# Start-up overlap: layer-norm scratch moved within the arena, first rotary/norm work issued ahead of the remaining modulation, weight loads reordered on the sync queue

A Trainium2 kernel in raw Bass, reviewed for correctness before it was run.

## The reference

~~~python
import numpy as np
import jax
import jax.numpy as jnp
def _softmax(x, axis=-1):
    return jax.nn.softmax(x, axis=axis)
def _gelu(x):
    return jax.nn.gelu(x, approximate=True)
def _silu(x):
    return jax.nn.silu(x)
def _sigmoid(x):
    return jax.nn.sigmoid(x)
def _layernorm(x, axis=-1, eps=1e-05):
    m = jnp.mean(x, axis=axis, keepdims=True)
    v = jnp.var(x, axis=axis, keepdims=True)
    return (x - m) / jnp.sqrt(v + eps)
def _scatter_add(tgt, idx, src, axis=0):
    return tgt.at[idx].add(src)
def _segment_sum(src, seg, n):
    return jax.ops.segment_sum(src, seg, n)
kernel_name = 'mk_adaln_d1_jaxref_r8_ec1303'
def setup_inputs(seed: int=0):
    np.random.seed(seed)
    _w = jnp.asarray
    def _L0_attn_setup():
        import jax, jax.numpy as jnp
        import numpy as np
        import math
        N_HEAD = 8
        def _rope(x):
            D = x.shape[-1]
            S = x.shape[-2]
            inv_freq = 1.0 / 10000.0 ** (jnp.arange(0, D, 2, dtype=jnp.float32) / D)
            t = jnp.arange(S, dtype=jnp.float32)
            freqs = jnp.repeat(t[:, None] * inv_freq[None, :], 2, axis=-1)
            cos = jnp.cos(freqs).astype(x.dtype)
            sin = jnp.sin(freqs).astype(x.dtype)
            xp = x.reshape(*x.shape[:-1], D // 2, 2)
            rot = jnp.stack((-xp[..., 1], xp[..., 0]), axis=-1).reshape(x.shape)
            return x * cos + rot * sin
        def _row_linear(x, Wo):
            B, S, P = x.shape
            E = Wo.shape[0]
            x = jnp.swapaxes(x, 1, 2).reshape(B, S, P)
            x = jnp.einsum('bsp,ep->bse', x, Wo)
            x = x.reshape(B, E, -1)
            return jnp.swapaxes(x, 1, 2)
        key = jax.random.key(seed)
        k0, k1, k2, k3, k4 = jax.random.split(key, 5)
        B, S, E, P = (4, 256, 128, 128)
        std = 1.0 / math.sqrt(E)
        return {'emb': jax.random.normal(k0, (B, S, E), dtype=jnp.float32), 'W1': jax.random.normal(k1, (P, E), dtype=jnp.float32) * std, 'W2': jax.random.normal(k2, (P, E), dtype=jnp.float32) * std, 'W3': jax.random.normal(k3, (P, E), dtype=jnp.float32) * std, 'Wo': jax.random.normal(k4, (E, P), dtype=jnp.float32) * std}
    _L0_attn_in = _L0_attn_setup()
    def _L0_ffn_setup():
        import jax, jax.numpy as jnp
        import numpy as np
        DIM = 128
        DEPTH = 6
        HEADS = 16
        DIM_HEAD = 64
        WINDOW = 32
        INNER = HEADS * DIM_HEAD
        DIM_INNER = int(DIM * 4 * 2 / 3)
        QK_SCALE = 8.0
        def shift_tokens(t):
            a, s = jnp.split(t, 2, -1)
            s = jnp.pad(s, ((0, 0), (1, 0), (0, 0)))[:, :-1]
            return jnp.concatenate([a, s], -1)
        def l2norm(t):
            return t / jnp.maximum(jnp.linalg.norm(t, axis=-1, keepdims=True), 1e-12)
        def rotate_half(x):
            x1, x2 = jnp.split(x, 2, -1)
            return jnp.concatenate([-x2, x1], -1)
        def rotary_tables(n):
            half = jnp.arange(0, DIM_HEAD, 2, dtype=jnp.float32)
            inv_freq = 1.0 / 10000.0 ** (half / DIM_HEAD)
            t = jnp.arange(n, dtype=jnp.float32)
            freqs = t[:, None] * inv_freq[None, :]
            freqs = jnp.concatenate([freqs, freqs], -1)
            base_scale = (half + 0.4 * DIM_HEAD) / (1.4 * DIM_HEAD)
            power = (t - n // 2) / (WINDOW // 2)
            scale = base_scale[None, :] ** power[:, None]
            scale = jnp.concatenate([scale, scale], -1)
            return (freqs, scale)
        def local_attention(q, k, v):
            b, h, n, d = q.shape
            w = WINDOW
            nw = n // w
            bq = q.reshape(b, h, nw, w, d)
            bk = k.reshape(b, h, nw, w, d)
            bv = v.reshape(b, h, nw, w, d)
            def look(t):
                p = jnp.pad(t, ((0, 0), (0, 0), (1, 0), (0, 0), (0, 0)))
                return jnp.concatenate([p[:, :, :nw], p[:, :, 1:]], axis=3)
            bk2, bv2 = (look(bk), look(bv))
            seq = jnp.arange(n).reshape(nw, w)
            seq_p = jnp.pad(seq, ((1, 0), (0, 0)), constant_values=-1)
            jt = jnp.concatenate([seq_p[:nw], seq_p[1:]], axis=1)
            it = seq[:, :, None]
            jb = jt[:, None, :]
            mask = (it < jb) | (it > jb + w) | (jb == -1)
            sim = jnp.einsum('bhwie,bhwje->bhwij', bq, bk2) * QK_SCALE
            sim = jnp.where(mask, -jnp.finfo(sim.dtype).max, sim)
            attn = jax.nn.softmax(sim, -1)
            out = jnp.einsum('bhwij,bhwje->bhwie', attn, bv2)
            return out.reshape(b, h, n, d)
        def attn_layer(x, Wqkv, qs, ksc, Wo):
            b, n, _ = x.shape
            qkv = x @ Wqkv
            q, k, v = jnp.split(qkv, 3, -1)
            sh = lambda t: t.reshape(b, n, HEADS, DIM_HEAD).transpose(0, 2, 1, 3)
            q, k, v = (sh(q), sh(k), sh(v))
            q = l2norm(q) * qs
            k = l2norm(k) * ksc
            freqs, scale = rotary_tables(n)
            cos, sin = (jnp.cos(freqs), jnp.sin(freqs))
            q = q * cos * scale + rotate_half(q) * sin * scale
            inv = 1.0 / scale
            k = k * cos * inv + rotate_half(k) * sin * inv
            out = local_attention(q, k, v)
            out = out.transpose(0, 2, 1, 3).reshape(b, n, INNER)
            return out @ Wo
        def ffn_layer(x, g, bln, W1, b1, W2, b2):
            mu = x.mean(-1, keepdims=True)
            var = ((x - mu) ** 2).mean(-1, keepdims=True)
            xn = (x - mu) / jnp.sqrt(var + 1e-05) * g + bln
            hg = xn @ W1 + b1
            a, gate = jnp.split(hg, 2, -1)
            return a * jax.nn.gelu(gate, approximate=False) @ W2 + b2
        key = jax.random.key(seed)
        ks = jax.random.split(key, 8)
        B, N = (2, 256)
        init = lambda k, shape: jax.random.normal(k, shape, jnp.float32) * 0.02
        return {'x': jax.random.normal(ks[0], (B, N, DIM), jnp.float32), 'Wqkv': init(ks[1], (DEPTH, DIM, 3 * INNER)), 'q_scale': jnp.ones((DEPTH, DIM_HEAD), jnp.float32), 'k_scale': jnp.ones((DEPTH, DIM_HEAD), jnp.float32), 'Wo': init(ks[2], (DEPTH, INNER, DIM)), 'ln_g': jnp.ones((DEPTH, DIM), jnp.float32), 'ln_b': jnp.zeros((DEPTH, DIM), jnp.float32), 'W1': init(ks[3], (DEPTH, DIM, 2 * DIM_INNER)), 'b1': jnp.zeros((DEPTH, 2 * DIM_INNER), jnp.float32), 'W2': init(ks[4], (DEPTH, DIM_INNER, DIM)), 'b2': jnp.zeros((DEPTH, DIM), jnp.float32)}
    _L0_ffn_in = _L0_ffn_setup()
    _L0_c = _w((lambda *s: np.random.randn(*s).astype(np.float32) * 0.05)(8, 128))
    _L0_wmod = _w((lambda *s: np.random.randn(*s).astype(np.float32) * 0.05)(128, 6 * 128) * 128 ** (-0.5))
    _d = {'L0_attn_emb': _L0_attn_in['emb'], 'L0_attn_W1': _L0_attn_in['W1'], 'L0_attn_W2': _L0_attn_in['W2'], 'L0_attn_W3': _L0_attn_in['W3'], 'L0_attn_Wo': _L0_attn_in['Wo'], 'L0_ffn_Wqkv': _L0_ffn_in['Wqkv'], 'L0_ffn_q_scale': _L0_ffn_in['q_scale'], 'L0_ffn_k_scale': _L0_ffn_in['k_scale'], 'L0_ffn_Wo': _L0_ffn_in['Wo'], 'L0_ffn_ln_g': _L0_ffn_in['ln_g'], 'L0_ffn_ln_b': _L0_ffn_in['ln_b'], 'L0_ffn_W1': _L0_ffn_in['W1'], 'L0_ffn_b1': _L0_ffn_in['b1'], 'L0_ffn_W2': _L0_ffn_in['W2'], 'L0_ffn_b2': _L0_ffn_in['b2'], 'L0_c': _L0_c, 'L0_wmod': _L0_wmod}
    _x0 = _d['L0_attn_emb']
    _d['L0_attn_emb'] = jax.random.normal(jax.random.fold_in(jax.random.key(seed), 1), (8, 256, 128), dtype=_x0.dtype)
    del _x0
    return _d
def reference(L0_attn_emb, L0_attn_W1, L0_attn_W2, L0_attn_W3, L0_attn_Wo, L0_ffn_Wqkv, L0_ffn_q_scale, L0_ffn_k_scale, L0_ffn_Wo, L0_ffn_ln_g, L0_ffn_ln_b, L0_ffn_W1, L0_ffn_b1, L0_ffn_W2, L0_ffn_b2, L0_c, L0_wmod):
    def _L0_attn_ref(emb, W1, W2, W3, Wo):
        import jax, jax.numpy as jnp
        import numpy as np
        import math
        N_HEAD = 8
        def _rope(x):
            D = x.shape[-1]
            S = x.shape[-2]
            inv_freq = 1.0 / 10000.0 ** (jnp.arange(0, D, 2, dtype=jnp.float32) / D)
            t = jnp.arange(S, dtype=jnp.float32)
            freqs = jnp.repeat(t[:, None] * inv_freq[None, :], 2, axis=-1)
            cos = jnp.cos(freqs).astype(x.dtype)
            sin = jnp.sin(freqs).astype(x.dtype)
            xp = x.reshape(*x.shape[:-1], D // 2, 2)
            rot = jnp.stack((-xp[..., 1], xp[..., 0]), axis=-1).reshape(x.shape)
            return x * cos + rot * sin
        def _row_linear(x, Wo):
            B, S, P = x.shape
            E = Wo.shape[0]
            x = jnp.swapaxes(x, 1, 2).reshape(B, S, P)
            x = jnp.einsum('bsp,ep->bse', x, Wo)
            x = x.reshape(B, E, -1)
            return jnp.swapaxes(x, 1, 2)
        B, S, E = emb.shape
        P = W1.shape[0]
        H = N_HEAD
        D = P // H
        q = jnp.einsum('bse,pe->bsp', emb, W1).reshape(B, H, S, D)
        k = jnp.einsum('bse,pe->bsp', emb, W2).reshape(B, H, S, D)
        v = jnp.einsum('bse,pe->bsp', emb, W3).reshape(B, H, S, D)
        q = _rope(q)
        k = _rope(k)
        scores = jnp.einsum('bhqd,bhkd->bhqk', q, k).astype(jnp.float32) / math.sqrt(H)
        attn = jax.nn.softmax(scores, axis=-1).astype(v.dtype)
        out = jnp.einsum('bhqk,bhkd->bhqd', attn, v)
        out = jnp.swapaxes(out, 1, 2).reshape(B, S, P)
        return _row_linear(out, Wo)
    def _L0_ffn_ref(x, Wqkv, q_scale, k_scale, Wo, ln_g, ln_b, W1, b1, W2, b2):
        import jax, jax.numpy as jnp
        import numpy as np
        DIM = 128
        DEPTH = 6
        HEADS = 16
        DIM_HEAD = 64
        WINDOW = 32
        INNER = HEADS * DIM_HEAD
        DIM_INNER = int(DIM * 4 * 2 / 3)
        QK_SCALE = 8.0
        def shift_tokens(t):
            a, s = jnp.split(t, 2, -1)
            s = jnp.pad(s, ((0, 0), (1, 0), (0, 0)))[:, :-1]
            return jnp.concatenate([a, s], -1)
        def l2norm(t):
            return t / jnp.maximum(jnp.linalg.norm(t, axis=-1, keepdims=True), 1e-12)
        def rotate_half(x):
            x1, x2 = jnp.split(x, 2, -1)
            return jnp.concatenate([-x2, x1], -1)
        def rotary_tables(n):
            half = jnp.arange(0, DIM_HEAD, 2, dtype=jnp.float32)
            inv_freq = 1.0 / 10000.0 ** (half / DIM_HEAD)
            t = jnp.arange(n, dtype=jnp.float32)
            freqs = t[:, None] * inv_freq[None, :]
            freqs = jnp.concatenate([freqs, freqs], -1)
            base_scale = (half + 0.4 * DIM_HEAD) / (1.4 * DIM_HEAD)
            power = (t - n // 2) / (WINDOW // 2)
            scale = base_scale[None, :] ** power[:, None]
            scale = jnp.concatenate([scale, scale], -1)
            return (freqs, scale)
        def local_attention(q, k, v):
            b, h, n, d = q.shape
            w = WINDOW
            nw = n // w
            bq = q.reshape(b, h, nw, w, d)
            bk = k.reshape(b, h, nw, w, d)
            bv = v.reshape(b, h, nw, w, d)
            def look(t):
                p = jnp.pad(t, ((0, 0), (0, 0), (1, 0), (0, 0), (0, 0)))
                return jnp.concatenate([p[:, :, :nw], p[:, :, 1:]], axis=3)
            bk2, bv2 = (look(bk), look(bv))
            seq = jnp.arange(n).reshape(nw, w)
            seq_p = jnp.pad(seq, ((1, 0), (0, 0)), constant_values=-1)
            jt = jnp.concatenate([seq_p[:nw], seq_p[1:]], axis=1)
            it = seq[:, :, None]
            jb = jt[:, None, :]
            mask = (it < jb) | (it > jb + w) | (jb == -1)
            sim = jnp.einsum('bhwie,bhwje->bhwij', bq, bk2) * QK_SCALE
            sim = jnp.where(mask, -jnp.finfo(sim.dtype).max, sim)
            attn = jax.nn.softmax(sim, -1)
            out = jnp.einsum('bhwij,bhwje->bhwie', attn, bv2)
            return out.reshape(b, h, n, d)
        def attn_layer(x, Wqkv, qs, ksc, Wo):
            b, n, _ = x.shape
            qkv = x @ Wqkv
            q, k, v = jnp.split(qkv, 3, -1)
            sh = lambda t: t.reshape(b, n, HEADS, DIM_HEAD).transpose(0, 2, 1, 3)
            q, k, v = (sh(q), sh(k), sh(v))
            q = l2norm(q) * qs
            k = l2norm(k) * ksc
            freqs, scale = rotary_tables(n)
            cos, sin = (jnp.cos(freqs), jnp.sin(freqs))
            q = q * cos * scale + rotate_half(q) * sin * scale
            inv = 1.0 / scale
            k = k * cos * inv + rotate_half(k) * sin * inv
            out = local_attention(q, k, v)
            out = out.transpose(0, 2, 1, 3).reshape(b, n, INNER)
            return out @ Wo
        def ffn_layer(x, g, bln, W1, b1, W2, b2):
            mu = x.mean(-1, keepdims=True)
            var = ((x - mu) ** 2).mean(-1, keepdims=True)
            xn = (x - mu) / jnp.sqrt(var + 1e-05) * g + bln
            hg = xn @ W1 + b1
            a, gate = jnp.split(hg, 2, -1)
            return a * jax.nn.gelu(gate, approximate=False) @ W2 + b2
        for i in range(DEPTH):
            x = attn_layer(shift_tokens(x), Wqkv[i], q_scale[i], k_scale[i], Wo[i]) + x
            x = ffn_layer(shift_tokens(x), ln_g[i], ln_b[i], W1[i], b1[i], W2[i], b2[i]) + x
        return x
    x = L0_attn_emb
    mod = (_silu(L0_c) @ L0_wmod).reshape(L0_c.shape[0], 6, 1, -1)
    sa, ca, ga, sb, cb, gb = (mod[:, 0], mod[:, 1], mod[:, 2], mod[:, 3], mod[:, 4], mod[:, 5])
    ga = (2 * (ga >= 0) - 1) * jnp.maximum(jnp.abs(ga), 0.25)
    gb = (2 * (gb >= 0) - 1) * jnp.maximum(jnp.abs(gb), 0.25)
    h = _layernorm(x, axis=-1) * (1 + ca) + sa
    x = x + ga * _L0_attn_ref(h, L0_attn_W1, L0_attn_W2, L0_attn_W3, L0_attn_Wo)
    h = _layernorm(x, axis=-1) * (1 + cb) + sb
    x = x + gb * _L0_ffn_ref(h, L0_ffn_Wqkv, L0_ffn_q_scale, L0_ffn_k_scale, L0_ffn_Wo, L0_ffn_ln_g, L0_ffn_ln_b, L0_ffn_W1, L0_ffn_b1, L0_ffn_W2, L0_ffn_b2)
    return x
_drawn_inputs = setup_inputs
def setup_inputs(seed=0):
    import zlib
    import numpy as np
    out = dict(_drawn_inputs(seed))
    spreads = {'L0_ffn_q_scale': (1.0, 0.6),
     'L0_ffn_k_scale': (1.0, 0.6),
     'L0_ffn_ln_g': (1.0, 0.6),
     'L0_ffn_ln_b': (0.0, 0.8),
     'L0_ffn_b1': (0.0, 0.8),
     'L0_ffn_b2': (0.0, 0.655)}
    factors = {'L0_ffn_W1': 7.423, 'L0_ffn_W2': 7.286}
    for name, (base, spread) in spreads.items():
        noise = np.random.default_rng([zlib.crc32(name.encode()), seed]).standard_normal(out[name].shape)
        drawn = base * np.exp(spread * noise) if base else spread * noise
        out[name] = jnp.asarray(drawn.astype(out[name].dtype))
    for name, factor in factors.items():
        out[name] = (out[name] * factor).astype(out[name].dtype)
    return out
~~~

## The kernel before

This version passed the check below.

Parts that the change does not touch are left out, as marked.

~~~python
from contextlib import ExitStack
import concourse.bass as bass
from concourse import mybir
ACT = mybir.ActivationFunctionType
ALU = mybir.AluOpType
AX = mybir.AxisListType
F32 = mybir.dt.float32
BF16 = mybir.dt.bfloat16
F32R = mybir.dt.float32r
P = 128
B, N, E = 8, 256, 128
T = B * N
DEPTH = 6
AH, AD = 8, 16
AG = E // AD
AW = 32
AT = N // AH
H, D = 16, 64
INNER = H * D
W = 32
SPAN = 64
U = N // P
HC = H // 2
VD = D + 1
ON = 66
VW = (H // 2) * (D + 1) + 8
HID = 341
HT = [(0, 128), (128, 128), (256, HID - 256)]
SLOTS = DEPTH * B
LAG = 3
CH = 512
NC = T // CH
HP = N + 1
NEG = -1e30
CREDIT = 8
LAST_BANKS = {SLOTS - 3: (7, 6, 1), SLOTS - 2: (4, 5, 2), SLOTS - 1: (7, 6, 1)}
C_ID, C_MEAN, C_SUM2, C_MASK = 0, 128, 256, 384
C_ROPE = C_MASK + 2 * SPAN
C_ROPE1 = C_ROPE + U * 4 * D
C_END = C_ROPE1 + AG * AT
L_G, L_B, L_B2, L_BA, L_BG, L_END = 0, 1, 2, 4, 7, 10
def build(nc, xT, w1s, w2s, w3T, woT, cT, wmod, wqkv, scales, wo, params, w1, w2, consts, out):
    with ExitStack() as ctx:
        def sb(name, shape, dt=F32):
            return ctx.enter_context(nc.sbuf_tensor(name, shape, dt))
        def sem(name):
            return ctx.enter_context(nc.semaphore(name))
# ... lines 48 to 71 left out
        v_nat = sb("v_nat", [P, 2, H // 2, VD])
        x_hi = sb("x_hi", [P, U, P], F32R)
        x_lo = sb("x_lo", [P, U, P], F32R)
        norm2 = sb("norm2", [P, 2 * H])
        norml = sb("norml", [P, 2 * H])
        rnorm = sb("rnorm", [P, 2 * H])
        rmax = sb("rmax", [P, H])
        rden = sb("rden", [P, H])
        f_a1 = sb("f_a1", [P, 2, CH])
        f_a2 = sb("f_a2", [P, CH])
        f_a3 = sb("f_a3", [P, NC, CH])
        f_x, f_c = f_a1[:, 0, 0:N], f_a1[:, 0, N:2 * N]
        f_y, f_r = f_a1[:, 1, 0:N], f_a1[:, 1, N:2 * N]
        f_sq = f_a2[:, 0:N]
        f_ga = f_a3[:, :, :].rearrange("p a b -> p (a b)").rearrange("p (k i t) -> p k i t", k=2, i=4)
        f_g, f_a = f_ga[:, 0, 0:3, :], f_ga[:, 1, 0:3, :]
        f_hi = sb("f_hi", [P, N], F32R)
        f_lo = sb("f_lo", [P, N], F32R)
        arena = sb("arena", [P, 14 * 1024])
        def take(at, *shape):
            n = 1
            for s in shape:
                n *= s
            assert at + n <= 14 * 1024
            v = arena[:, at:at + n]
            if len(shape) == 2:
                v = v.rearrange("p (a b) -> p a b", a=shape[0])
            elif len(shape) == 3:
                v = v.rearrange("p (a b c) -> p a b c", a=shape[0], b=shape[1])
            return v
        t_cos = take(0, U, 2, INNER)
        t_sin = take(4096, 2, INNER)
        sq = take(6144, 2, INNER)
        q_t = take(8192, H // 2, P)
        s_sb = take(9216, 2, HC, SPAN)
        p_t = take(10240, H // 2, P)
        o_n = take(11264, INNER)
        o_t = take(12288, H // 2, N)
        ln_xc = take(2048, NC, CH)
        ln_sq = take(4096, NC, CH)
        ln_r = take(6144, NC, CH)
        a_h = take(0, T)
        a_q = take(2048, AG, T // 4)
        a_k = take(6144, AG, T // 4)
        a_w1 = take(11264, AG, 2 * AD)
        a_w2 = take(11520, AG, 2 * AD)
        a_w3 = take(11776, E)
        a_wo = take(11904, E)
        a_cT = take(12032, B)
        a_sil = take(12040, B)
        a_wm = take(12288, 6 * E)
        a_v = (v_sb[:, :, :, :].rearrange("p u w c -> p (u w c)")[:, 0:4 * 2 * AH * 2 * AW]
               .rearrange("p (j i k d) -> p j i k d", j=4, i=2 * AH, k=2))
        a_qs = f_a1[:, 0, :].rearrange("p (k c t) -> p k c t", k=2, c=2)
        a_ks = f_a1[:, 1, :].rearrange("p (k t) -> p k t", k=2)
        a_vs = f_a2[:, :].rearrange("p (k j h d) -> p k j h d", k=2, j=4, h=2)
        a_p = take(0, 8, N)
        a_pts = [h[:, 0:2048].rearrange("p (a b c) -> p a b c", a=8, b=2) for h in (h1, h0)]
        a_of = take(10240, 2, P)
        a_o = f_a3[:, :, :].rearrange("p j (c b h d) -> p j c b h d", c=2, b=2, h=AH)
        a_o_i = f_a3[:, :, :].rearrange("p j (c i d) -> p j c i d", c=2, d=AD)
        a_max = sb("a_max", [P, 8])
        a_nmax = sb("a_nmax", [P, 8])
        a_rden = sb("a_rden", [P, 2, 4])
        ps = ctx.enter_context(nc.psum_tensor("ps", [P, 8, 512], F32))
        def pair_of_banks(g):
            return ps[:, 2 * g:2 * g + 2, :]
        names = """
        const_loaded x_loaded a_loaded c_loaded mean_loaded mod_loaded w_a_loaded w_1_loaded w_2_loaded w_q_loaded w_s_loaded
        p_n_loaded p_h_loaded p_o_loaded zeroed bf_ready
        silu_e silu_1 silu_r silu_ready mod_mm mod_ready gate_abs gate_sign
        ln_mean ln_centred ln_squared ln_var ln_log ln_rstd ln_normed ln_scaled
        a_zeroed a_v_mm a_v_ready a_proj a_roped a_summed a_k_ready a_staged a_v_staged a_scored a_maxed
        a_negated a_exped
        a_turned a_pt_ready a_pv a_o_copied a_o_turned a_recip a_o_ready a_out_mm x1_ready h0_ready
        f_shifted f_mean f_centred f_squared f_var f_log f_rstd f_normed f_scaled
        f_high f_split w1_high w1_ready
        f_gate_up f_value_up f_gated f_prod f_down f_done
        w_high wq_ready wk_ready wv_ready rope_even rope_odd x_high x_split q_proj k_proj v_proj squared roped
        normed guarded logged inverted rope_added q_scaled k_scaled q_turned k_turned q_copied k_copied v_copied v_moved
        scored maxed centred exped p_turned p_copied attended recip o_normed
        o_turned o_copied projected att_done final_done stored pe_waited pool_waited
        """.split()
        s = {n: sem(n) for n in names}
        x1_c = x1[:, :].rearrange("p (c t) -> p c t", c=NC)
        def ln_mean(pe, c):
            pe.matmul(ps[:, c, :], mean_w, x1_c[:, c, :], start=True, stop=True).then_inc(s["ln_mean"], 1)
        def ln_var(pe, c, k):
            pe.wait_ge(s["ln_squared"], NC * k + c + 1)
            pe.matmul(ps[:, 4 + c, :], mean_w, ln_sq[:, c, :], start=True, stop=True).then_inc(s["ln_var"], 1)
        def ln_centre(dve, c, k):
            dve.wait_ge(s["ln_mean"], NC * k + c + 1)
            dve.tensor_tensor(ln_xc[:, c, :], x1_c[:, c, :], ps[:, c, :], ALU.subtract).then_inc(s["ln_centred"], 1)
        def ln_divide(dve, c, k):
            dve.wait_ge(s["ln_rstd"], NC * k + c + 1)
            dve.wait_ge(s["ln_centred"], NC * k + c + 1)
            dve.tensor_tensor(ln_xc[:, c, :], ln_xc[:, c, :], ln_r[:, c, :], ALU.mult).then_inc(s["ln_normed"], 1)
        def ln_square(act, c, k):
            act.wait_ge(s["ln_centred"], NC * k + c + 1)
            act.activation(ln_sq[:, c, :], ln_xc[:, c, :], ACT.Square).then_inc(s["ln_squared"], 1)
        def ln_inverse(act, c, k):
            act.wait_ge(s["ln_var"], NC * k + c + 1)
            act.activation(ln_r[:, c, :], ps[:, 4 + c, :], ACT.Ln, bias=1e-5).then_inc(s["ln_log"], 1)
            act.wait_ge(s["ln_log"], NC * k + c + 1)
            act.activation(ln_r[:, c, :], ln_r[:, c, :], ACT.Exp, scale=-0.5).then_inc(s["ln_rstd"], 1)
        credited = """
        f_shifted f_mean f_centred f_squared f_var f_log f_rstd f_normed f_scaled
# ... lines 179 to 190 left out
        def snap(engine, value):
            return value if isinstance(value, int) else engine.snap(value)
        block = ctx.enter_context(nc.Block())
        @block.sync
        def _(sp):
# ... lines 196 to 204 left out
            sp.dma_start(a_wo, woT).then_inc(s["a_loaded"], 16)
            def load_qkv(layer):
                sp.wait_ge(s["wv_ready"], CREDIT + 16 * layer)
                sp.dma_start(wqkv_sb[:, :], wqkv[layer, :, :]).then_inc(s["w_q_loaded"], 16)
                sp.wait_ge(s["rope_odd"], CREDIT + B * layer)
                sp.dma_start(scl[:, :, :], scales[layer, :, :].unsqueeze(0).to_broadcast([P, 4, D]))\
                  .then_inc(s["w_s_loaded"], 16)
            def load_out(layer):
                sp.wait_ge(s["projected"], CREDIT + B * layer)
                sp.dma_start(wo_sb[:, :, :], wo[layer, :, :].rearrange("(c p) e -> p c e", p=P))\
                  .then_inc(s["w_a_loaded"], 16)
            def load_up(layer):
                sp.wait_ge(s["w1_ready"], CREDIT + B * layer)
                sp.dma_start(w1_sb[:, :], w1[layer, :, :]).then_inc(s["w_1_loaded"], 16)
            def load_norm(layer):
                sp.wait_ge(s["f_scaled"], CREDIT + B * layer)
                sp.dma_start(par[:, L_G:L_B2], params[layer, :, L_G:L_B2]).then_inc(s["p_n_loaded"], 16)
            def load_hidden(layer):
                sp.wait_ge(s["f_prod"], CREDIT + 3 * B * layer)
                sp.dma_start(par[:, L_BA:L_END], params[layer, :, L_BA:L_END]).then_inc(s["p_h_loaded"], 16)
            def load_down(layer):
                sp.wait_ge(s["f_down"], CREDIT + B * layer)
                sp.dma_start(w2_sb[:, 0:2, :], w2[layer, 0:256, :].rearrange("(c p) e -> p c e", p=P))\
                  .then_inc(s["w_2_loaded"], 16)
                sp.dma_start(w2_sb[0:HT[2][1], 2, :], w2[layer, 256:HID, :]).then_inc(s["w_2_loaded"], 16)
                sp.wait_ge(s["f_done"], CREDIT + B * layer)
                sp.dma_start(par[:, L_B2:L_BA], params[layer, :, L_B2:L_BA]).then_inc(s["p_o_loaded"], 16)
            def move_v(pair, m):
                n = 2 * pair + m
                moved = CREDIT + 16 * (18 * pair + 10 * m)
                sp.wait_ge(s["v_copied"], CREDIT + n + 1)
                sp.wait_ge(s["v_moved"], moved)
                sp.wait_ge(s["attended"], CREDIT + 2 * n - 2)
                for w in range(4):
                    for c in range(2):
                        lo, hi = max(W * (w - 1), 0), W * (w + 1)
                        sp.dma_start(v_sb[D * c + SPAN - (hi - lo):D * c + SPAN, m, w, 0:H // 2 * VD],
                                     v_nat[lo:hi, c, :, :].rearrange("p h d -> p (h d)"))\
                          .then_inc(s["v_moved"], 16)
            def carry_v(pair):
                moved, done = CREDIT + 16 * (18 * pair + 8), CREDIT + 4 * pair
                sp.wait_ge(s["v_moved"], moved)
                sp.wait_ge(s["attended"], done)
                for c in range(2):
                    sp.dma_start(v_sb[D * c:D * c + W, 1, 0, 0:H // 2 * VD],
                                 v_sb[D * c + W:D * c + SPAN, 0, 3, 0:H // 2 * VD]).then_inc(s["v_moved"], 16)
            def two_steps(pair):
                move_v(pair, 0)
                carry_v(pair)
                move_v(pair, 1)
            def layer_body(layer, more):
                first = snap(sp, layer * B)
                if more:
                    load_qkv(layer + 1)
                load_up(layer)
                load_out(layer)
                two_steps(snap(sp, first + 1))
                load_norm(layer)
                two_steps(snap(sp, first + 2))
                load_hidden(layer)
                two_steps(snap(sp, first + 3))
                load_down(layer)
                with sp.Fori(LAG, B if more else B - 1) as b:
                    two_steps(sp.snap(first + b + 1))
            load_qkv(0)
            sp.wait_ge(s["zeroed"], 6)
            two_steps(0)
            layer_body(0, True)
            with sp.Fori(1, DEPTH - 1) as layer:
                layer_body(layer, True)
            layer_body(DEPTH - 1, False)
            for first, end in ((0, 2), (2, 4), (4, 6), (6, 7), (7, 8)):
                sp.wait_ge(s["final_done"], end)
                sp.dma_start(out[:, N * first:N * end], x1[:, N * first:N * end]).then_inc(s["stored"], 16)
            sp.wait_ge(s["stored"], 16 * 5)
        @block.gpsimd
        def _(pool):
            pool.memset(v_sb[:, :, :, :], 1.0).then_inc(s["a_zeroed"], 1)
            pool.memset(v_nat[:, :, :, :], 1.0).then_inc(s["zeroed"], 1)
            pool.memset(w1_hi[:, :, :].bitcast(F32), 0.0).then_inc(s["zeroed"], 1)
            pool.memset(w1_lo[:, :, :].bitcast(F32), 0.0).then_inc(s["zeroed"], 1)
            pool.memset(k_t[:, :, :], 0.0).then_inc(s["zeroed"], 1)
            def low(pair, m):
                n = 2 * pair + m
                col = (pair & (B - 1)) * HP + P * m
                pool.wait_ge(s["x_high"], CREDIT + 2 * n + 2)
                pool.tensor_tensor(x_lo[0:64, m, :], h0[0:64, bass.ds(col + 1, P)],
                                   x_hi[0:64, m, :].bitcast(F32), ALU.subtract).then_inc(s["x_split"], 1)
                pool.wait_ge(s["x_split"], CREDIT + 2 * n + 1)
                pool.tensor_tensor(x_lo[64:128, m, :], h0[64:128, bass.ds(col, P)],
                                   x_hi[64:128, m, :].bitcast(F32), ALU.subtract).then_inc(s["x_split"], 1)
                pool.wait_ge(s["x_split"], CREDIT + 2 * n + 2)
            def rotate(pair, m, j):
                n = 2 * pair + m
                pool.wait_ge(s["roped"], CREDIT + 4 * n + 2 * j + 2)
                pool.tensor_tensor(t_cos[:, m, j, :], t_cos[:, m, j, :], t_sin[:, j, :], ALU.add)\
                    .then_inc(s["rope_added"], 1)
            def scale(pair, m):
                n = 2 * pair + m
                pool.wait_ge(s["inverted"], CREDIT + n + 1)
                for j, done in ((0, "q_scaled"), (1, "k_scaled")):
                    pool.wait_ge(s["rope_added"], CREDIT + 2 * n + j + 1)
                    x = t_cos[:, m, j, :].rearrange("p (h d) -> p h d", h=H)
                    pool.tensor_tensor(x, x, rnorm[:, H * j:H * j + H].unsqueeze(2).to_broadcast([P, H, D]),
                                       ALU.mult).then_inc(s[done], 1)
            def table(layer, m):
# ... lines 311 to 335 left out
            def rest(f):
                pool.wait_ge(s["f_high"], CREDIT + f + 1)
                pool.tensor_tensor(f_lo[:, :], f_y, f_hi[:, :].bitcast(F32), ALU.subtract).then_inc(s["f_split"], 1)
            def slot(g, norm=True, ahead=True, more=True, after=None, layer=None):
                f = g - 2
                if norm:
# ... lines 342 to 350 left out
                if ahead:
# ... lines 352 to 358 left out
                    if after == 6:
                        split_weights(layer, 1)
                    if more:
                        low(g + 2, 0)
                if norm:
# ... lines 364 to 410 left out
            with pool.Fori(SLOTS - 5, SLOTS - 2) as g:
                slot(pool.snap(g))
            slot(SLOTS - 2, more=False)
            slot(SLOTS - 1, ahead=False)
            for f in (SLOTS - 2, SLOTS - 1):
# ... lines 416 to 419 left out
        def _(pe):
            pe.wait_ge(s["mean_loaded"], 16)
            pe.wait_ge(s["x_loaded"], 16)
            for c in range(NC):
                ln_mean(pe, c)
            pe.wait_ge(s["mod_loaded"], 16)
# ... lines 426 to 428 left out
            mm.then_inc(s["mod_mm"], 1)
            for c in range(NC):
                if c == NC - 1:
                    pe.wait_ge(s["mod_ready"], 1)
                ln_var(pe, c, 0)
# ... lines 434 to 440 left out
            for n, w in enumerate((a_w1, a_w2)):
                for g in range(AG):
# ... lines 443 to 445 left out
                    for j in range(4):
                        mm = pe.matmul(ps[32 * j:32 * j + 32, i % 4, :], w[:, g, :],
                                       a_h[:, CH * j:CH * j + CH], start=True, stop=True)
                    mm.then_inc(s["a_proj"], 1)
            for g in range(AG):
# ... lines 451 to 483 left out
            def a_attend(i, k):
                pe.wait_ge(s["a_pt_ready"], CREDIT + 2 * i + 2)
                pe.wait_ge(s["a_v_staged"], i + 1)
                if not (isinstance(i, int) and i == 0):
                    pe.wait_ge(s["a_o_copied"], i)
                for c in range(2):
# ... lines 490 to 495 left out
            def a_turn_o(i):
# ... lines 497 to 500 left out
                mm.then_inc(s["a_o_turned"], 1)
            def a_step(i, k, turn_before=True, attend_before=True, more=True):
                if more:
                    a_scores(i + 1, 1 - k, 0)
                a_turn(i, 0)
                if turn_before:
                    a_turn_o(i - 2)
                if attend_before:
                    a_attend(i - 1, 1 - k)
                if more:
                    a_scores(i + 1, 1 - k, 1)
                a_turn(i, 1)
# ... lines 513 to 519 left out
            a_step(2 * AH - 2, 0)
            a_step(2 * AH - 1, 1, more=False)
            a_turn_o(2 * AH - 2)
            a_attend(2 * AH - 1, 1)
# ... lines 524 to 596 left out
            def scores(pair, m, g):
# ... lines 598 to 602 left out
                for w in range(2):
                    first = int(m == 0 and w == 0)
                    for c in range(2):
                        r = slice(D * c, D * c + D)
# ... lines 607 to 657 left out
            def project_out(pair, half):
                if half == 0:
                    pe.wait_ge(s["o_copied"], CREDIT + 2 * pair + 2)
                    pe.wait_ge(s["w_a_loaded"], 16 * layer_of(pair) + 16)
                    pe.wait_ge(s["centred"], CREDIT + 4 * pair + 5 if not isinstance(pair, int) or pair < SLOTS - 1
                               else CREDIT + 4 * pair + 4)
                for c in range(4 * half, 4 * half + 4):
# ... lines 665 to 768 left out
            q(0, 0)
            pe.wait_ge(s["ln_log"], 2 * NC)
            k(0, 0)
            v(0, 0)
# ... lines 773 to 798 left out
        def _(act):
            act.preload_act_table_set("natural_log_exp_and_others")
            act.wait_ge(s["c_loaded"], 16)
            act.activation(a_sil, a_cT, ACT.Exp, scale=-1.0).then_inc(s["silu_e"], 1)
            for c in range(NC):
                ln_square(act, c, 0)
            act.wait_ge(s["mod_mm"], 1)
            act.activation(mod[:, :, :].rearrange("p k b -> p (k b)"), ps[:, 7, 0:6 * B], ACT.Copy)\
               .then_inc(s["mod_ready"], 1)
            for c in range(NC):
                ln_inverse(act, c, 0)
            def round_weights(layer, j):
# ... lines 811 to 866 left out
            def square_of(pair, m, j):
# ... lines 868 to 870 left out
                act.activation(sq[:, j, :], pair_of_banks((1, 3)[j]).rearrange("p a b -> p (a b)"),
                               ACT.Square).then_inc(s["squared"], 1)
            def inverse_norms(pair, m):
                n = 2 * pair + m
                act.wait_ge(s["guarded"], CREDIT + n + 1)
# ... lines 876 to 940 left out
            def gates(f, gate_2=7, gates_01=1):
                act.wait_ge(s["p_h_loaded"], 16 * layer_of(f) + 16)
                act.wait_ge(s["f_prod"], CREDIT + 3 * f)
                for i in (2, 0, 1):
# ... lines 945 to 947 left out
                    act.activation(f_g[0:size, i, :], ps[0:size, gate_2 if i == 2 else gates_01, N * (i % 2):][:, 0:N],
                                   ACT.Gelu, bias=par[0:size, L_BG + i:L_BG + i + 1]).then_inc(s["f_gated"], 1)
            def slot(g, ff=True, norm=True, out=True, ahead=True, more=True, after=None, layer=None):
                if ff:
                    act.preload_act_table_set("gelu_and_others")
# ... lines 953 to 970 left out
                if ahead:
                    copy_v(g + 1, 0)
                    inverse_norms(g + 1, 0)
                exps(g, 1, 0)
                if norm:
                    round_norm(g - 2)
                if after == 6:
                    round_weights(layer, 0)
                if after == 2:
                    round_up(layer)
                copy_p(g, 1, 0)
                exps(g, 1, 1)
                if more:
                    high(g + 2, 0)
                copy_p(g, 1, 1)
                if after == 6:
                    round_weights(layer, 1)
                if ahead:
                    square_of(g + 1, 1, 0)
                if out:
                    square(g - 1)
                if ahead:
                    square_of(g + 1, 1, 1)
                    copy_k(g + 1, 0)
                if out:
                    inverse_deviation(g - 1)
                if ahead:
                    copy_q(g + 1, 0)
                copy_o(g, 1)
                if ahead:
                    copy_v(g + 1, 1)
                    inverse_norms(g + 1, 1)
            ln_square(act, 0, 1)
            ln_square(act, 1, 1)
            ln_inverse(act, 0, 1)
            ln_square(act, 2, 1)
            ln_inverse(act, 1, 1)
            ln_square(act, 3, 1)
            act.wait_ge(s["zeroed"], 6)
            act.wait_ge(s["h0_ready"], 1)
            high(0, 0)
            high(0, 1)
            ln_inverse(act, 2, 1)
            ln_inverse(act, 3, 1)
            square_of(0, 0, 0)
            square_of(0, 0, 1)
            copy_v(0, 0)
            act.wait_ge(s["h0_ready"], B)
            high(1, 0)
            inverse_norms(0, 0)
            square_of(0, 1, 0)
            square_of(0, 1, 1)
            copy_k(0, 0)
            copy_q(0, 0)
            copy_v(0, 1)
            inverse_norms(0, 1)
            slot(0, ff=False, norm=False, out=False)
            slot(1, ff=False, norm=False)
            slot(2, ff=False, after=2, layer=0)
            with act.Fori(0, DEPTH - 1) as layer:
                first = act.snap(layer * B)
                with act.Fori(LAG, 6) as b:
                    slot(act.snap(first + b))
                slot(act.snap(first + 6), after=6, layer=layer + 1)
                slot(act.snap(first + 7), after=7, layer=layer + 1)
                with act.Fori(8, 10) as b:
                    slot(act.snap(first + b))
                slot(act.snap(first + 10), after=2, layer=layer + 1)
            with act.Fori(SLOTS - 5, SLOTS - 2) as g:
                slot(act.snap(g))
            slot(SLOTS - 2, more=False)
            slot(SLOTS - 1, ahead=False, more=False)
            act.preload_act_table_set("gelu_and_others")
            gates(SLOTS - 3, 7, 6)
            round_norm(SLOTS - 2)
            shift(SLOTS - 1)
            square(SLOTS - 1)
            act.preload_act_table_set("natural_log_exp_and_others")
            inverse_deviation(SLOTS - 1, ps[:, 3, N:2 * N])
            act.preload_act_table_set("gelu_and_others")
            gates(SLOTS - 2, 4, 5)
            round_norm(SLOTS - 1)
            gates(SLOTS - 1, 7, 6)
        @block.vector
        def _(dve):
            for name in credited:
                dve.sem_inc(s[name], CREDIT)
            dve.wait_ge(s["silu_e"], 1)
            dve.tensor_scalar(a_sil, a_sil, 1.0, None, ALU.add).then_inc(s["silu_1"], 1)
            dve.wait_ge(s["silu_1"], 1)
            dve.reciprocal(a_sil, a_sil).then_inc(s["silu_r"], 1)
            dve.wait_ge(s["silu_r"], 1)
            dve.tensor_tensor(a_sil, a_sil, a_cT, ALU.mult).then_inc(s["silu_ready"], 1)
            dve.wait_ge(s["x_loaded"], 16)
            for c in range(NC):
                ln_centre(dve, c, 0)
            dve.wait_ge(s["mod_ready"], 1)
# ... lines 1068 to 1096 left out
            for n, dst in enumerate((a_q, a_k)):
                for g in range(AG):
                    i = n * AG + g
                    dve.wait_ge(s["a_proj"], i + 1)
                    dve.tensor_tensor(dst[:, g, :].rearrange("p (i t) -> p i t", t=AT),
                                      ps[:, i % 4, :].rearrange("p (i t) -> p i t", t=AT),
                                      tab[:, g, :].unsqueeze(1).to_broadcast([P, CH // AT, AT]), ALU.mult)\
                       .then_inc(s["a_roped"], 1)
            def a_stage(i, k):
                if not isinstance(i, int) or i >= 2:
                    dve.wait_ge(s["a_scored"], CREDIT + 2 * i - 2)
                dve.tensor_copy(a_qs[:, k, :, :].rearrange("p c (g t) -> p c g t", g=AG),
# ... lines 1109 to 1125 left out
            def a_normalise(i):
# ... lines 1127 to 1130 left out
                dve.tensor_tensor(a_o_i[:, :, :, bass.ds(i, 1), :].rearrange("p j c i d -> p c j (i d)"),
                                  o[:, :, :, 0:AD], a_rden[:, :, :].unsqueeze(3).to_broadcast([P, 2, 4, AD]),
                                  ALU.mult).then_inc(s["a_o_ready"], 1)
            def a_step(i, k, turned=True, attended=True, more=True, stage=True):
                if stage:
                    a_stage(i + 2, k)
                if more:
                    a_maximum(i + 1, 0)
                if turned:
                    a_normalise(i - 2)
                if attended:
                    a_copy_o(i - 1)
                if more:
                    a_maximum(i + 1, 1)
            dve.wait_ge(s["a_roped"], 2 * AG)
            dve.wait_ge(s["a_k_ready"], AG)
            a_stage(0, 0)
            a_stage(1, 1)
            a_maximum(0, 0)
            a_maximum(0, 1)
            a_step(0, 0, turned=False, attended=False)
            a_step(1, 1, turned=False)
            with dve.Fori(1, AH - 1) as two:
                a_step(dve.snap(2 * two), 0)
                a_step(dve.snap(2 * two + 1), 1)
            a_step(2 * AH - 2, 0, stage=False)
            a_step(2 * AH - 1, 1, more=False, stage=False)
            a_normalise(2 * AH - 2)
            a_copy_o(2 * AH - 1)
            a_normalise(2 * AH - 1)
            def a_residual(c):
                dve.wait_ge(s["a_out_mm"], c + 1)
                for b in (2 * c, 2 * c + 1):
                    dve.scalar_tensor_tensor(x1[:, N * b:N * b + N], ps[:, c, N * (b % 2):][:, 0:N],
                                             gate[:, 0, b:b + 1], x1[:, N * b:N * b + N], ALU.mult, ALU.add)\
                       .then_inc(s["x1_ready"], 1)
            def modulate(c):
                ln_divide(dve, c, 1)
                dve.wait_ge(s["ln_normed"], NC + c + 1)
                for b in (2 * c, 2 * c + 1):
                    dve.tensor_scalar(h0[:, HP * b + 1:HP * b + HP], xc[:, N * b:N * b + N], mod[:, 4, b:b + 1],
                                      mod[:, 3, b:b + 1], ALU.mult, ALU.add).then_inc(s["h0_ready"], 1)
            a_residual(0)
            a_residual(1)
            ln_centre(dve, 0, 1)
            a_residual(2)
            ln_centre(dve, 1, 1)
            a_residual(3)
            ln_centre(dve, 2, 1)
            dve.wait_ge(s["zeroed"], 6)
            modulate(0)
            ln_centre(dve, 3, 1)
            for c in range(1, NC):
                modulate(c)
            def rope_products(pair, m, j):
                n = 2 * pair + m
                dve.wait_ge(s["rope_odd" if m else "rope_even"], CREDIT + pair + 1)
                dve.wait_ge(s["q_proj" if j == 0 else "k_proj"], CREDIT + n + 1)
                dve.wait_ge(s["q_turned" if j == 0 else "k_turned"], CREDIT + n - 1)
                dve.wait_ge(s["rope_added"], CREDIT + 2 * n - 1 + j)
                src = pair_of_banks((1, 3)[j])
                tc, ts = rope[:, m, 2 * j, :], rope[:, m, 2 * j + 1, :]
                dve.tensor_tensor(t_cos[:, m, j, :].rearrange("p (h d) -> p h d", h=H),
                                  src.rearrange("p a (h d) -> p (a h) d", h=8),
                                  tc.unsqueeze(1).to_broadcast([P, H, D]), ALU.mult).then_inc(s["roped"], 1)
                dve.tensor_tensor(t_sin[:, j, :].rearrange("p (h s d) -> p h s d", h=H, s=2),
                                  src.rearrange("p a (h s d) -> p (a h) s d", h=8, s=2)[:, :, ::-1, :],
                                  ts.rearrange("p (s d) -> p s d", s=2).unsqueeze(1)
                                  .to_broadcast([P, H, 2, D // 2]), ALU.mult).then_inc(s["roped"], 1)
            def norms(pair, m):
                n = 2 * pair + m
                for j in range(2):
                    dve.wait_ge(s["squared"], CREDIT + 2 * n + 1 + j)
                    dve.wait_ge(s["logged"], CREDIT + n)
                    dve.tensor_reduce(norm2[:, H * j:H * j + H], sq[:, j, :].rearrange("p (h d) -> p h d", h=H),
                                      AX.X, ALU.add).then_inc(s["normed"], 1)
                dve.wait_ge(s["normed"], CREDIT + 2 * n + 2)
                dve.tensor_scalar(norm2[:, :], norm2[:, :], 1e-24, None, ALU.max).then_inc(s["guarded"], 1)
            def centre(pair, m, g):
                n = 2 * pair + m
                dve.wait_ge(s["scored"], CREDIT + 2 * n + g + 1)
                src = pair_of_banks(2 * g)[:, :, 0:4 * SPAN].rearrange("p a (h k) -> p a h k", h=4)
                mx = rmax[:, HC * g:HC * g + HC].rearrange("p (h a) -> p a h", a=2)
                dve.tensor_reduce(mx, src, AX.X, ALU.max)\
                   .then_inc(s["maxed"], 1)
                dve.wait_ge(s["maxed"], CREDIT + 2 * n + g + 1)
                dve.wait_ge(s["p_turned"], CREDIT + 2 * n)
                dve.tensor_tensor(s_sb[:, g, :, :].rearrange("p (h a) k -> p a h k", a=2), src,
                                  mx.unsqueeze(3).to_broadcast([P, 2, 4, SPAN]), ALU.subtract).then_inc(s["centred"], 1)
            def normalise(pair, m, g):
                n = 2 * pair + m
                dve.wait_ge(s["attended"], CREDIT + 2 * n + g + 1)
                o = pair_of_banks(2 - g)[:, :, 0:4 * ON].rearrange("p a (h k) -> p a h k", h=4)
                rd = rden[:, HC * g:HC * g + HC].rearrange("p (a h) -> p a h", a=2)
# ... lines 1225 to 1249 left out
                    dve.scalar_tensor_tensor(f_a[0:size, i, :],
                                             (value_2 if i == 2 else values_01[:, N * i:N * i + N])[0:size],
                                             par[0:size, L_BA + i:L_BA + i + 1], f_g[0:size, i, :],
                                             ALU.add, ALU.mult).then_inc(s["f_prod"], 1)
            def add(f, bank=0):
                dve.wait_ge(s["f_down"], CREDIT + f + 1)
                dve.wait_ge(s["p_o_loaded"], 16 * layer_of(f) + 16)
                dve.scalar_tensor_tensor(of_sequence(h0, f), ps[:, bank, 0:N], par[:, L_B2:L_B2 + 1],
                                         of_sequence(h1, f), ALU.add, ALU.add).then_inc(s["f_done"], 1)
            def slot(g, out=True, ff=True, ahead=True):
                centre(g, 0, 0)
                centre(g, 0, 1)
                if ahead:
                    rope_products(g + 1, 0, 0)
                    rope_products(g + 1, 0, 1)
                if out:
                    residual(g - 1)
                if ff:
                    products(g - LAG)
                normalise(g, 0, 0)
                normalise(g, 0, 1)
                if ahead:
                    norms(g + 1, 0)
                centre(g, 1, 0)
                centre(g, 1, 1)
                if ahead:
                    rope_products(g + 1, 1, 0)
                    rope_products(g + 1, 1, 1)
                if ff:
                    add(g - LAG)
                if out:
                    subtract_mean(g - 1)
                normalise(g, 1, 0)
                normalise(g, 1, 1)
                if ahead:
                    norms(g + 1, 1)
            def final(b):
                dve.wait_ge(s["f_done"], CREDIT + SLOTS - B + b + 1)
                dve.scalar_tensor_tensor(x1[:, N * b:N * b + N], h0[:, HP * b + 1:HP * b + HP], gate[:, 1, b:b + 1],
                                         x1[:, N * b:N * b + N], ALU.mult, ALU.add).then_inc(s["final_done"], 1)
            dve.wait_ge(s["h0_ready"], B)
            dve.wait_ge(s["a_pt_ready"], CREDIT + 4 * AH)
            dve.wait_ge(s["a_pv"], CREDIT + 2 * AH)
            for m in range(U):
                rope_products(0, m, 0)
                rope_products(0, m, 1)
                norms(0, m)
            dve.memset(h1[:, :].rearrange("p (b t) -> p b t", b=B)[:, :, 0:1], 0.0)
            slot(0, out=False, ff=False)
            with dve.Fori(1, LAG) as g:
                slot(dve.snap(g), ff=False)
            with dve.Fori(LAG, SLOTS - 1) as g:
                slot(dve.snap(g))
            slot(SLOTS - 1, ahead=False)
            def last(f):
                a, b, c = LAST_BANKS[f]
                products(f, ps[:, c, :], ps[:, a, N:2 * N])
            for b in range(B - LAG):
                final(b)
            last(SLOTS - 3)
            residual(SLOTS - 1)
            add(SLOTS - 3, 7)
            final(B - 3)
            subtract_mean(SLOTS - 1, 3)
            last(SLOTS - 2)
            add(SLOTS - 2, 4)
            final(B - 2)
            last(SLOTS - 1)
            add(SLOTS - 1, 7)
            final(B - 1)
def constants():
    import numpy as np
    f = np.float32
    c = np.zeros((P, C_END), f)
    c[:, C_ID:C_ID + P] = np.eye(P, dtype=f)
    c[:, C_MEAN:C_MEAN + P] = f(1 / 128)
    i = np.arange(P)
    c[:, C_SUM2:C_SUM2 + P] = (i[:, None] // 32 == i[None] // 32) & (i[:, None] % 16 == i[None] % 16)
    slot = np.arange(SPAN)[None]
    place = (i % W)[:, None]
    for first in range(2):
        seen = (slot >= place) & (slot <= place + W) & (slot >= W * first * (i % D < W)[:, None])
        at = C_MASK + SPAN * first
        c[:, at:at + SPAN] = np.where(seen, f(0), f(NEG))
    half = np.arange(0, D, 2, dtype=f)
    inv = f(1) / f(10000.0) ** (half / f(D))
    t = np.arange(N, dtype=f)
# ... lines 1337 to 1350 left out
    c[:, C_ROPE1:] = np.tile(both.transpose(2, 1, 0).reshape(2 * AD, AG * AT), (4, 1))
    return c
def kernel(**inputs):
# ... lines 1354 to 1385 left out
    args = [nc.dram_tensor(n, a.shape, mybir.dt.from_np(a.dtype), kind="ExternalInput").ap()
            for n, a in arrays.items()]
    out = nc.dram_tensor("out", (E, T), F32, kind="ExternalOutput").ap()
# ... lines 1389 to 1392 left out
~~~

## The change

The change shortens the hand-over from the attention block to the first local-attention layer. DVE now does the rotary products and norms of sequence 0, half 0, as soon as its q and k projections exist, and modulates the remaining six sequences afterwards. ScalarE waits only for the sequences it reads. `ln_r` moves onto the `o_t` region so that `sq` can be written while layer-norm factors are still needed. On the sync queue, layer 0's up and output weights load early, and the next layer's qkv weights load later in each layer.

~~~diff
--- before.py
+++ after.py
@@ -108,9 +108,9 @@
         o_n = take(11264, INNER)
         o_t = take(12288, H // 2, N)
         ln_xc = take(2048, NC, CH)
         ln_sq = take(4096, NC, CH)
-        ln_r = take(6144, NC, CH)
+        ln_r = take(12288, NC, CH)
         a_h = take(0, T)
         a_q = take(2048, AG, T // 4)
         a_k = take(6144, AG, T // 4)
         a_w1 = take(11264, AG, 2 * AD)
@@ -253,21 +253,24 @@
                 carry_v(pair)
                 move_v(pair, 1)
             def layer_body(layer, more):
                 first = snap(sp, layer * B)
-                if more:
-                    load_qkv(layer + 1)
-                load_up(layer)
-                load_out(layer)
+                if not isinstance(layer, int) or layer > 0:
+                    load_up(layer)
+                    load_out(layer)
                 two_steps(snap(sp, first + 1))
                 load_norm(layer)
                 two_steps(snap(sp, first + 2))
                 load_hidden(layer)
                 two_steps(snap(sp, first + 3))
                 load_down(layer)
+                if more:
+                    load_qkv(layer + 1)
                 with sp.Fori(LAG, B if more else B - 1) as b:
                     two_steps(sp.snap(first + b + 1))
             load_qkv(0)
+            load_up(0)
+            load_out(0)
             sp.wait_ge(s["zeroed"], 6)
             two_steps(0)
             layer_body(0, True)
             with sp.Fori(1, DEPTH - 1) as layer:
@@ -1013,18 +1016,19 @@
             ln_inverse(act, 2, 1)
             ln_inverse(act, 3, 1)
             square_of(0, 0, 0)
             square_of(0, 0, 1)
+            inverse_norms(0, 0)
             copy_v(0, 0)
-            act.wait_ge(s["h0_ready"], B)
+            act.wait_ge(s["h0_ready"], 2)
             high(1, 0)
-            inverse_norms(0, 0)
             square_of(0, 1, 0)
             square_of(0, 1, 1)
             copy_k(0, 0)
             copy_q(0, 0)
             copy_v(0, 1)
             inverse_norms(0, 1)
+            act.wait_ge(s["h0_ready"], B)
             slot(0, ff=False, norm=False, out=False)
             slot(1, ff=False, norm=False)
             slot(2, ff=False, after=2, layer=0)
             with act.Fori(0, DEPTH - 1) as layer:
@@ -1179,10 +1183,8 @@
             ln_centre(dve, 2, 1)
             dve.wait_ge(s["zeroed"], 6)
             modulate(0)
             ln_centre(dve, 3, 1)
-            for c in range(1, NC):
-                modulate(c)
             def rope_products(pair, m, j):
                 n = 2 * pair + m
                 dve.wait_ge(s["rope_odd" if m else "rope_even"], CREDIT + pair + 1)
                 dve.wait_ge(s["q_proj" if j == 0 else "k_proj"], CREDIT + n + 1)
@@ -1286,15 +1288,19 @@
             def final(b):
                 dve.wait_ge(s["f_done"], CREDIT + SLOTS - B + b + 1)
                 dve.scalar_tensor_tensor(x1[:, N * b:N * b + N], h0[:, HP * b + 1:HP * b + HP], gate[:, 1, b:b + 1],
                                          x1[:, N * b:N * b + N], ALU.mult, ALU.add).then_inc(s["final_done"], 1)
-            dve.wait_ge(s["h0_ready"], B)
             dve.wait_ge(s["a_pt_ready"], CREDIT + 4 * AH)
             dve.wait_ge(s["a_pv"], CREDIT + 2 * AH)
-            for m in range(U):
-                rope_products(0, m, 0)
-                rope_products(0, m, 1)
-                norms(0, m)
+            rope_products(0, 0, 0)
+            rope_products(0, 0, 1)
+            norms(0, 0)
+            for c in range(1, NC):
+                modulate(c)
+            dve.wait_ge(s["h0_ready"], B)
+            rope_products(0, 1, 0)
+            rope_products(0, 1, 1)
+            norms(0, 1)
             dve.memset(h1[:, :].rearrange("p (b t) -> p b t", b=B)[:, :, 0:1], 0.0)
             slot(0, out=False, ff=False)
             with dve.Fori(1, LAG) as g:
                 slot(dve.snap(g), ff=False)
~~~

## The check

The check is the build for the chip, then a run in the instruction-level simulator with its race detector on. The run must end, and the outputs must be finite and agree with the reference within bounds. The ways it can end:

A. it passes
B. a data race: two accesses to the same memory (SBUF, PSUM or DRAM) that nothing orders, a PSUM bank conflict among them
C. a semaphore race: a wait that different increments can meet, or an increment or clear that is not ordered with a wait and can change what the wait sees
D. deadlock or hang: instructions wait on each other for ever, whether the build finds the cycle, the simulator stops, or the run times out
E. NaN or inf turns up in an output or on the way
F. wrong values: finite, but they differ from the reference by more than the check allows
G. a read of memory that was never written or still holds another tile's data, or an access out of bounds
H. the build refuses the kernel: no space, an operand or instruction that the hardware rules do not allow, or a check of the builder such as low-precision accumulation
I. the chip stops the program with an error

## The review, before the run

**`ln_r` at 12288.** It spans 12288..14336, which exactly meets the `14 * 1024` assert. It now shares bytes with `a_wm` (12288..13056) and `o_t`.
- First pass: PE reads `a_wm` before `mod_mm`. ACT runs `act.wait_ge(s["mod_mm"], 1)` before any `ln_inverse(act, c, 0)`. Safe.
- Second pass: the last reads are `ln_divide(c, 1)` on DVE. `modulate` waits on `ln_normed` before it increments `h0_ready`. ACT's first `copy_o` is inside `slot(0)`, after `act.wait_ge(s["h0_ready"], B)`. Safe.

**Why the move is needed.** `sq` is 6144..8192, the old `ln_r`. DVE now calls `norms(0, 0)` before `modulate(1)`, so `sq` must be filled while `ln_r[:, 1:4]` is live. At the new address they are disjoint.

**`t_cos` and `t_sin` against layer-norm scratch.**
- `rope_products(0, 0, j)` writes `t_cos[:, 0]`, 0..2048. `ln_xc` is 2048..4096, so later modulation keeps its data.
- `a_p` is also 0..2048. The `a_pt_ready` and `a_pv` waits still precede the first product.
- `t_sin`, 4096..6144, covers `ln_sq`, which PE reads in `ln_var(c, 1)`. DVE no longer observes all of `ln_rstd` first. However, `q(0, 0)` is followed directly by `pe.wait_ge(s["ln_log"], 2 * NC)`, so every second-pass `ln_var` must be issued before `q(0, 0)`. PE matmuls complete in order, as the Trainium skill's "TensorE: Matmul & The Clock Gate" states. `q_proj` therefore covers those reads and, through `ln_squared`, ACT's writes.
- `rope_products(0, 1, j)` covers `ln_xc`. It follows all `modulate(c)` and `dve.wait_ge(s["h0_ready"], B)`. Safe.

**`h0`.** `high(1, 0)` and `low(1, 0)` read 128 columns from 257 or 258, all in sequence 1. `modulate(0)` increments `h0_ready` for b = 0 and b = 1, so the wait for 2 suffices. DVE is the only visible incrementer. Later sequences are read in slots, after the wait for `B`.

**Cycles.** `inverse_norms(0, 0)` needs `guarded`, which needs DVE's first products and ACT's two squares. Both squares precede it on ACT. The products need `q_proj` and `k_proj`, and `k(0, 0)` precedes `v(0, 0)` on PE, so `copy_v(0, 0)` is not required. `modulate(1..3)` needs `ln_rstd`, issued on ACT before the squares. For n = 0 the `rope_added`, `q_turned` and `logged` thresholds are at most `CREDIT`.

**Sync queue.**
- `load_up(0)` and `load_out(0)` wait only for `CREDIT`. Layer 0 skips them in `layer_body`. A `Fori` register is not an `int`, and layer 5 exceeds 0, so each weight set loads exactly once per layer.
- `load_qkv(layer + 1)` follows `load_down`, whose waits need f = 8·layer − 1, finished in slot first+2. ACT's `round_weights(layer+1, ...)` first runs in slot first+6. There is no cycle, and the `wv_ready` and `rope_odd` guards are unchanged.

**Scratch written during the overlap.** Before the wait for `B`, ACT fills `rnorm`, `v_nat`, `x_hi`, `sq`, `k_t` and `q_t` (8192..9216). None touches `ln_xc` or the new `ln_r`. Shapes, dtypes and arithmetic are unchanged.

**Least trusted place.** `copy_v(0, 0)` now follows `inverse_norms(0, 0)`, the reverse of the order in `slot`. If a left-out PE wait used `q_scaled` or `k_scaled` to imply that v's banks had been drained, the swap would expose a PSUM race. A dedicated `v_copied` semaphore exists, and turns of half 0 are likely to follow `q(0, 1)`. That makes such reliance improbable, though the shown lines cannot exclude it. A left-out Pool wait on `h0_ready` before table 0, or an alias of `w1_sb` or `wo_sb` during attention, would also matter. Nothing shown suggests either.

Chances: A 80%, B 8%, C 1%, D 6%, E 1%, F 2%, G 1%, H 1%, I 0%.

Forecast: A

## The result

The version passed the check. It also gave the right result on a Trainium2 chip.

## An earlier try

An earlier version of this change failed with a data race:

~~~text
RaceCondition: Single-core race (core 0)
WRITE(arena) without proper synchronization with prior op READ(arena) which is DVE instruction #221, but this WRITE is only synchronized with DVE instructions through #220.
Prior Instruction I-7480 : DVE TensorScalarPtr wait:S[ln_normed]>=8 out=[dt.float32@h0_set+1543:[[2056, 128], [1, 256]]] in=[dt.float32@arena_set+3584:[[14336, 128], [1, 256]], dt.float32@mod_set+38:[[48, 128], [1, 1]], dt.float32@mod_set+30:[[48, 128], [1, 1]]] op0=AluOpType.mult reverse0=False op1=AluOpType.add reverse1=False apply_transpose=False is_tensor_scalar_addr=False is_scalar_tensor_tensor=False is_tensor_tensor_scan=False negate_second_output=False  update:S[h0_ready]++1
Current Instruction I-7492 : DVE TensorTensor wait:S[rope_added]>=10 out=[dt.float32@arena_set+3072:[[14336, 128], [1, 1024]]] in=[dt.float32@ps_set+3072:[[4096, 128], [1, 1024]], dt.float32@rope_set+384:[[512, 128], [0, 16], [1, 64]]] op=AluOpType.mult  update:S[roped]++1
~~~

From that version to this one:

~~~diff
--- before.py
+++ after.py
@@ -1013,26 +1013,27 @@
             act.wait_ge(s["h0_ready"], 1)
             high(0, 0)
             high(0, 1)
             ln_inverse(act, 2, 1)
             ln_inverse(act, 3, 1)
             square_of(0, 0, 0)
             square_of(0, 0, 1)
             inverse_norms(0, 0)
             copy_v(0, 0)
-            act.wait_ge(s["h0_ready"], B)
+            act.wait_ge(s["h0_ready"], 2)
             high(1, 0)
             square_of(0, 1, 0)
             square_of(0, 1, 1)
             copy_k(0, 0)
             copy_q(0, 0)
             copy_v(0, 1)
             inverse_norms(0, 1)
+            act.wait_ge(s["h0_ready"], B)
             slot(0, ff=False, norm=False, out=False)
             slot(1, ff=False, norm=False)
             slot(2, ff=False, after=2, layer=0)
             with act.Fori(0, DEPTH - 1) as layer:
                 first = act.snap(layer * B)
                 with act.Fori(LAG, 6) as b:
                     slot(act.snap(first + b))
                 slot(act.snap(first + 6), after=6, layer=layer + 1)
                 slot(act.snap(first + 7), after=7, layer=layer + 1)
@@ -1289,18 +1290,19 @@
                 dve.scalar_tensor_tensor(x1[:, N * b:N * b + N], h0[:, HP * b + 1:HP * b + HP], gate[:, 1, b:b + 1],
                                          x1[:, N * b:N * b + N], ALU.mult, ALU.add).then_inc(s["final_done"], 1)
             dve.wait_ge(s["a_pt_ready"], CREDIT + 4 * AH)
             dve.wait_ge(s["a_pv"], CREDIT + 2 * AH)
             rope_products(0, 0, 0)
             rope_products(0, 0, 1)
             norms(0, 0)
             for c in range(1, NC):
                 modulate(c)
+            dve.wait_ge(s["h0_ready"], B)
             rope_products(0, 1, 0)
             rope_products(0, 1, 1)
             norms(0, 1)
             dve.memset(h1[:, :].rearrange("p (b t) -> p b t", b=B)[:, :, 0:1], 0.0)
             slot(0, out=False, ff=False)
             with dve.Fori(1, LAG) as g:
                 slot(dve.snap(g), ff=False)
             with dve.Fori(LAG, SLOTS - 1) as g:
                 slot(dve.snap(g))
~~~

## Which parts matter

Each of these was run through the same check:

- the change without its part at lines 1017 to 1020 (from `copy_v(0, 0)`) of the kernel before: passed the check
- the change without its part at lines 1027 to 1027 (from `slot(0, ff=False, norm=False, out=False)`) of the kernel before: passed the check
- the change without its part at lines 1183 to 1296 (from `for c in range(1, NC):`) of the kernel before: passed the check

## Why

**The tightest place is `ln_xc` under `t_cos`.** `ln_xc` is 2048..4096 of `arena`. `t_cos[:, 1, 0]` is 2048..3072 and `t_cos[:, 1, 1]` is 3072..4096. The change places `modulate(1)` to `modulate(3)` directly in front of `rope_products(0, 1, j)`, and all of these run on DVE.

What orders them is the moved `dve.wait_ge(s["h0_ready"], B)`. Each modulating `tensor_scalar` reads `xc` and ends in `.then_inc(s["h0_ready"], 1)`. There are eight of them, so a count of 8 means that every read has finished.

The earlier try lacked that wait and failed. The tool's reader has output `h0_set+1543` = 257·6 + 1, so it is b = 6 of `modulate(3)`. It reads `arena_set+3584`, which is chunk 3. The writer is the cosine product for m = 1, j = 1, at 3072..4096.

`modulate(3)` still waited on `ln_normed` at 8, the end of its own `ln_divide`. That orders DVE up to the divide and not the two scalings after it. This agrees with "only synchronized with DVE instructions through #220". The j = 0 product overlaps only chunks 0 and 1, whose reads lie before that divide, so it was not the one reported.

The earlier try did have `act.wait_ge(s["h0_ready"], B)` on ScalarE. It could not help, because, as the report implies, `rope_products(0, 1, 1)` waits on nothing that ScalarE does after that line.

**`ln_r` and `sq`.** The old `ln_r` and `sq` are both 6144..8192. `norms(0, 0)` waits for both squares, and `ln_divide(1..3, 1)` now comes later on DVE. At the old address those divides would read squares in place of reciprocal deviations (not run). The new range, 12288..14336, is free at that time. PE has finished with `a_wm` once `act.wait_ge(s["mod_mm"], 1)` passes, and `copy_o` first runs in `slot(0)`.

**ScalarE's waits.** The wait for 2 before `high(1, 0)` is enough, since `modulate(0)` increments for sequences 0 and 1. A wait for 1 would leave sequence 1 unordered by that line (not run).

The later wait for `B` before `slot(0)` is redundant: the change without it passed. `inverse_norms(0, 1)` waits for `guarded` at `CREDIT + 2`. That increment comes from `norms(0, 1)`, which follows DVE's own wait for 8.

**No cycle.** On ScalarE, both `square_of(0, 0, j)` stand before any wait for `B`. On DVE, `norms(0, 0)` stands before `modulate(1)`. Had the ScalarE wait for `B` stood above the squares, it would wait for DVE's increments while DVE's `norms(0, 0)` waited for `squared` (not run). The run without the part at lines 1017 to 1020 keeps that wait below the squares, and it passed.

**The other parts do not need the new DVE order.** With DVE's old order kept and the rest changed, the kernel also passed. So the `ln_r` move, the sync-queue order and the ScalarE order do not rely on the new DVE order.

**Sync queue.** `load_up(0)` and `load_out(0)` are issued once before `layer_body(0, True)`, which skips them through `not isinstance(layer, int) or layer > 0`. The number of loads per layer is unchanged.

**Not settled.** No run kept the old `ln_r` address under the new DVE order, and none left out a sync-queue part. The waits inside `square_of`, `copy_v` and the PE loop are among the left-out lines, so their exact role in the overlap is not shown.

## On a chip

The simulator pass alone left open how DVE instructions overlap on silicon; the chip result does not show that overlap, but this version did give the right result on a Trainium2 chip. What the earlier try would do on a chip is not shown: the Trainium skill's "VectorE: DVE Perf Modes" measures stale reads after writes with no semaphore between two DVE instructions, but gives no measurement for a write after a read.

## The review in hindsight

The forecast was right. The step that decided it was "`rope_products(0, 1, j)` covers `ln_xc`. It follows all `modulate(c)` and `dve.wait_ge(s["h0_ready"], B)`. Safe." The earlier try failed at exactly this overlap, and it lacked exactly that wait. The sentence puts program order and the wait side by side, though only the wait does the ordering; the verdict is right, but it does not say so, nor count that `ln_normed` at 8 stops one step short of the last two scalings.

Two smaller points remain. The least trust went to the new order of `copy_v(0, 0)` and `inverse_norms(0, 0)`, yet this version and the run with the old order both passed, so either order holds. The review also rested `copy_o` on ScalarE's wait for `B` before `slot(0)`. That wait is sufficient but redundant: `inverse_norms` shows a wait on `guarded` at `CREDIT + n + 1`, which for `inverse_norms(0, 1)` already carries DVE's wait for 8.

The arena arithmetic and the wait for 2 were argued correctly.

## What to carry to other kernels

When work on one engine is moved so that a writer lands behind a reader of the same bytes, look for a wait on the reader's own completion; the earlier try shows that queue order on DVE does not satisfy the race detector. A wait inside the preceding code counts only up to the instruction that increments it: here `ln_normed` covered the divide but not the scalings that followed. A wait on another engine helps only if the writer waits, directly or through other engines, on something which that engine does afterwards. Recompute scratch aliases with numbers whenever the lifetimes of two views are made to overlap.
